# A hand-scheduled single-core kernel for causal attention, layernorm, top-k routed FFN and second layernorm, with per-engine queues sorted by position keys

A Trainium2 kernel in raw Bass, reviewed for correctness before it was run.

## The reference

~~~python
import numpy as np
import jax
import jax.numpy as jnp
def _softmax(x, axis=-1):
    return jax.nn.softmax(x, axis=axis)
def _gelu(x):
    return jax.nn.gelu(x, approximate=True)
def _silu(x):
    return jax.nn.silu(x)
def _sigmoid(x):
    return jax.nn.sigmoid(x)
def _layernorm(x, axis=-1, eps=1e-05):
    m = jnp.mean(x, axis=axis, keepdims=True)
    v = jnp.var(x, axis=axis, keepdims=True)
    return (x - m) / jnp.sqrt(v + eps)
def _scatter_add(tgt, idx, src, axis=0):
    return tgt.at[idx].add(src)
def _segment_sum(src, seg, n):
    return jax.ops.segment_sum(src, seg, n)
kernel_name = 'mk_seq_postln_d1_jaxref_r4_cfb98f'
def setup_inputs(seed: int=0):
    np.random.seed(seed)
    _w = jnp.asarray
    def _L0_attn_setup():
        import jax, jax.numpy as jnp
        import numpy as np
        B, T, C = (8, 512, 256)
        key = jax.random.key(seed)
        ks = jax.random.split(key, 5)
        s_in = 1.0 / np.sqrt(C)
        s3 = 1.0 / np.sqrt(3 * C)
        return {'x': jax.random.normal(ks[0], (B, T, C), dtype=jnp.float32), 'w_attn': jax.random.normal(ks[1], (C, 3 * C), dtype=jnp.float32) * s_in, 'b_attn': jnp.zeros((3 * C,), dtype=jnp.float32), 'w_proj': jax.random.normal(ks[2], (C, C), dtype=jnp.float32) * s_in, 'b_proj': jnp.zeros((C,), dtype=jnp.float32)}
    _L0_attn_in = _L0_attn_setup()
    def _L0_ffn_setup():
        import jax, jax.numpy as jnp
        import numpy as np
        CAPACITY_RATIO = 0.75
        key = jax.random.key(seed)
        k1, k2, k3 = jax.random.split(key, 3)
        B, L, D = (4, 2048, 256)
        x = jax.random.normal(k1, (B, L, D), dtype=jnp.float32)
        w_router = jax.random.normal(k2, (D,), dtype=jnp.float32) * 0.02
        w_block = jax.random.normal(k3, (D, D), dtype=jnp.float32) * 0.02
        return {'x': x, 'w_router': w_router, 'w_block': w_block}
    _L0_ffn_in = _L0_ffn_setup()
    _d = {'L0_attn_x': _L0_attn_in['x'], 'L0_attn_w_attn': _L0_attn_in['w_attn'], 'L0_attn_b_attn': _L0_attn_in['b_attn'], 'L0_attn_w_proj': _L0_attn_in['w_proj'], 'L0_attn_b_proj': _L0_attn_in['b_proj'], 'L0_ffn_w_router': _L0_ffn_in['w_router'], 'L0_ffn_w_block': _L0_ffn_in['w_block']}
    _x0 = _d['L0_attn_x']
    _d['L0_attn_x'] = jax.random.normal(jax.random.fold_in(jax.random.key(seed), 1), (2, 4096, 256), dtype=_x0.dtype)
    del _x0
    return _d
def reference(L0_attn_x, L0_attn_w_attn, L0_attn_b_attn, L0_attn_w_proj, L0_attn_b_proj, L0_ffn_w_router, L0_ffn_w_block):
    def _L0_attn_ref(x, w_attn, b_attn, w_proj, b_proj):
        import jax, jax.numpy as jnp
        import numpy as np
        B, T, C = (8, 512, 256)
        Bv, Tv, Cv = x.shape
        qkv = x @ w_attn + b_attn
        q, k, v = jnp.split(qkv, 3, axis=-1)
        mask = jnp.where(jnp.tril(jnp.ones((Tv, Tv), dtype=jnp.bool_)), 0.0, -10000000000.0)
        attn = jnp.einsum('btc,bsc->bts', q, k) / jnp.sqrt(jnp.float32(Cv)) + mask
        attn = jax.nn.softmax(attn, axis=-1)
        out = jnp.einsum('bts,bsc->btc', attn, v)
        return out @ w_proj + b_proj
    def _L0_ffn_ref(x, w_router, w_block):
        import jax, jax.numpy as jnp
        import numpy as np
        CAPACITY_RATIO = 0.75
        B, L, D = x.shape
        k = max(1, int(L * CAPACITY_RATIO))
        scores = jnp.einsum('bld,d->bl', x, w_router)
        _, top_idx = jax.lax.top_k(scores, k)
        selected = jnp.take_along_axis(x, top_idx[:, :, None], axis=1)
        processed = jax.nn.gelu(jnp.einsum('bkd,de->bke', selected, w_block))
        batch_idx = jnp.arange(B)[:, None]
        out = x.at[batch_idx, top_idx].set(processed)
        return out
    x = L0_attn_x
    x = _layernorm(x + _L0_attn_ref(x, L0_attn_w_attn, L0_attn_b_attn, L0_attn_w_proj, L0_attn_b_proj), axis=-1)
    x = _layernorm(x + _L0_ffn_ref(x, L0_ffn_w_router, L0_ffn_w_block), axis=-1)
    return x
_drawn_inputs = setup_inputs
def setup_inputs(seed=0):
    import zlib
    import numpy as np
    out = dict(_drawn_inputs(seed))
    spreads = {'L0_attn_b_attn': (0.0, 0.1), 'L0_attn_b_proj': (0.0, 0.1)}
    factors = {}
    for name, (base, spread) in spreads.items():
        noise = np.random.default_rng([zlib.crc32(name.encode()), seed]).standard_normal(out[name].shape)
        drawn = base * np.exp(spread * noise) if base else spread * noise
        out[name] = jnp.asarray(drawn.astype(out[name].dtype))
    for name, factor in factors.items():
        out[name] = (out[name] * factor).astype(out[name].dtype)
    return out
~~~

## The kernel

A first version; none has passed the check yet.

The kernel computes the whole block on one core. It folds the query and key weights into one matrix `A`, folds the output projection into the values, and keeps fp32 accuracy by splitting operands into float32r high and low parts. `pe_order` fixes one interleaving of projections, score blocks and probability-value products. Every other engine's work gets a key relative to those positions, and each queue is sorted by key. The top 75% of tokens is found by a radix search over the score bits. Each batch's FFN pass then reuses the score ring and the PSUM banks.

~~~python
from contextlib import ExitStack
import numpy as np
import concourse.bass as bass
from concourse import mybir
F32 = mybir.dt.float32
F32R = mybir.dt.float32r
BF16 = mybir.dt.bfloat16
I32 = mybir.dt.int32
U32 = mybir.dt.uint32
ALU = mybir.AluOpType
ACT = mybir.ActivationFunctionType
AX = mybir.AxisListType
P = 128
B, T, C = 2, 4096, 256
CC = C // P
GQ = 256
QT = GQ // P
NG = T // GQ
NT = T // P
VW = C + 2
TOPK = max(1, int(T * 0.75))
EPS = 1e-5
SCALE = 1.0 / float(np.sqrt(C))
MASKED = -1e10 / SCALE
NSB = 3
NR = 20
NPB = 2
LEAD = 18
RADIX = 16
def pe_order(b):
    scores, pv = [("proj", b, 0)], []
    for g in range(NG):
        for j in [g] + list(range(g)):
            scores.append(("s", b, g, j))
            pv.append(("pv", b, g, j))
        scores.append(("mt", b, g))
        if g + 1 < NG:
            scores.append(("proj", b, g + 1))
        scores.append(("mb", b, g))
    out, done_pv, lead, mb_done = [], 0, 0, -1
    si = 0
    while si < len(scores) or done_pv < len(pv):
        nxt = scores[si] if si < len(scores) else None
        nextpv = pv[done_pv] if done_pv < len(pv) else None
        can_pv = nextpv is not None and nextpv[2] <= mb_done
        can_s = nxt is not None
        if can_s and nxt[0] == "s":
            can_s = lead < LEAD and (nextpv is None or nxt[2] < nextpv[2] + 2)
        if can_s and nxt[0] == "proj":
            can_s = nextpv is None or nxt[2] < nextpv[2] + 3
        if can_s and nxt[0] == "mb":
            can_s = nextpv is None or nxt[2] < nextpv[2] + 2
        last_was_s = bool(out) and out[-1][0] == "s"
        ahead = lead - (nextpv[2] + 1 if nextpv else 0)
        take_s = can_s and (not can_pv or nxt[0] != "s" or not last_was_s or ahead < 2)
        if take_s:
            out.append(nxt)
            si += 1
            if nxt[0] == "s":
                lead += 1
            if nxt[0] == "mb":
                mb_done = nxt[2]
        else:
            assert can_pv
            out.append(nextpv)
            done_pv += 1
            lead -= 1
    return out
def program(nc, x, xt, w_attn_t, b_attn, w_proj, b_proj, w_router, w_block, out):
    steps = [s for b in range(B) for s in pe_order(b)]
    pos = {s: float(n) for n, s in enumerate(steps)}
    pairs = [s[1:] for s in steps if s[0] == "s"]
    pair_no = {p: n for n, p in enumerate(pairs)}
    pv_list = [s[1:] for s in steps if s[0] == "pv"]
    assert pairs == pv_list
    NP = len(pairs)
    fills = []
    for s in steps:
        if s[0] == "proj":
            fills += [("q", *s[1:])] + [("v", *s[1:], t) for t in range(QT)]
        elif s[0] == "s":
            fills.append(s)
    fill_no = {f: n for n, f in enumerate(fills)}
    diag_no = {p: n for n, p in enumerate([p for p in pairs if p[1] == p[2]])}
    off_no = {p: n for n, p in enumerate([p for p in pairs if p[1] != p[2]])}
    gid = lambda b, g: b * NG + g
    vid = lambda b, g, t: gid(b, g) * QT + t
    x_rows = x.rearrange("b (n p) c -> b p n c", p=P)
    out_rows = out.rearrange("b (n p) c -> b p n c", p=P)
    xt_rows = xt.rearrange("b (k p) t -> b p k t", p=P)
    wt_rows = w_attn_t.rearrange("(s k p) c -> s p k c", p=P, k=CC)
    bias_cols = b_attn.rearrange("(s k p) -> p s k", p=P, k=CC)
    ctx = ExitStack()
    with ctx:
        sb = lambda name, shape, dt=F32: ctx.enter_context(nc.sbuf_tensor(name, shape, dt))
        psum = lambda name: ctx.enter_context(nc.psum_tensor(name, [P, 512], F32))
        sem = lambda name: ctx.enter_context(nc.semaphore(name))
        f32 = lambda ap: ap.bitcast(F32)
        x1_dram = nc.dram_tensor("x1_scratch", (B, T, C), F32, kind="Internal").ap()
        x1_rows = x1_dram.rearrange("b (n p) c -> b p n c", p=P)
        xT = [sb("xT_hi", [P, CC, T], F32R), sb("xT_lo", [P, CC, T], F32R)]
        V = [sb("V_hi", [P, NT, VW], F32R), sb("V_lo", [P, NT, C], F32R)]
        ring = sb("ring", [P, NR, 512])
        pexp = [sb("pexp_hi", [P, NPB, 512], F32R), sb("pexp_lo", [P, NPB, 512], F32R)]
        qT = [sb("qT_hi", [P, 2, CC, GQ], F32R), sb("qT_lo", [P, 2, CC, GQ], F32R)]
        xraw = sb("xraw", [P, 2, CC, GQ])
        A = [sb("A_hi", [P, CC, C], F32R), sb("A_lo", [P, CC, C], F32R)]
        WV = [sb("WV_hi", [P, CC, VW], F32R), sb("WV_lo", [P, CC, VW], F32R)]
        WB = [sb("WB_hi", [P, CC, C], F32R), sb("WB_lo", [P, CC, C], F32R)]
        runmax = sb("runmax", [P, 512])
        foldmax = sb("foldmax", [P, GQ])
        maxdiag = sb("maxdiag", [P, QT, P])
        maxrow = sb("maxrow", [P, 2, GQ])
        xres = sb("xres", [P, 2, QT, C])
        sqscr = sb("sqscr", [P, C])
        mask = sb("mask", [P, QT, GQ])
        ident = sb("ident", [P, P])
        ones = sb("ones", [P, P])
        tri_bf = sb("tri_bf", [P, P], BF16)
        ones_bf = sb("ones_bf", [P, P], BF16)
        b_tot = sb("b_tot", [P, C])
        wr = sb("wr", [P, C])
        bcols = sb("bcols", [P, 3, CC])
        bq_wide, bv_wide = (ring[:, 5, n * C:(n + 1) * C].rearrange("p (k m) -> p k m", k=CC) for n in range(2))
        bp_row = sb("bp_row", [1, C])
        ucol = sb("ucol", [P, CC])
        bqbk = sb("bqbk", [P, 1])
        row_const = sb("row_const", [P, NT])
        mcol = sb("mcol", [P, 3, QT])
        rsum = sb("rsum", [P, QT])
        bnst = sb("bnst", [P, QT, 6])
        mv = sb("mv", [P, 2, QT, 2])
        half = sb("half", [P, QT])
        rstd = sb("rstd", [P, 6, QT])
        score = sb("score", [P, NT])
        keyi = sb("keyi", [P, 3, NT], I32)
        keyf = sb("keyf", [P, 4, NT])
        jtab = sb("jtab", [P, RADIX])
        cand = sb("cand", [P, RADIX])
        cmp = sb("cmp", [P, RADIX, NT], BF16)
        cnt = sb("cnt", [P, 2, RADIX])
        base = sb("base", [P, 20])
        gteq = sb("gteq", [P, 2, NT], BF16)
        tie = sb("tie", [P, 5, NT])
        zero_nt = sb("zero_nt", [P, NT])
        sel = sb("sel", [P, NT])
        unsel = sb("unsel", [P, NT])
        sbank = [psum(f"sbank{n}") for n in range(NSB)]
        misc = psum("misc")
        obank = [[psum(f"obank{n}{t}") for t in range(QT)] for n in range(2)]
        mt_ps = misc[:, 0:GQ].rearrange("p (t k) -> p t k", t=QT)
        mb_ps = misc[:, GQ:2 * GQ]
        ld_w, ld_ffw = sem("ld_w"), sem("ld_ffw")
        ld_xt = [sem("ld_xt0"), sem("ld_xt1")]
        ld_x = [sem("ld_x0"), sem("ld_x1")]
        st_x1 = [sem("st_x1_0"), sem("st_x1_1")]
        ld_f = [sem("ld_f0"), sem("ld_f1")]
        st_o = [sem("st_o0"), sem("st_o1")]
        g_const, g_wide, v_const = sem("g_const"), sem("g_wide"), sem("v_const")
        p_prep, v_prep, v_prephi = sem("p_prep"), sem("v_prep"), sem("v_prephi")
        a_xhi, g_xlo = sem("a_xhi"), sem("g_xlo")
        p_fill = sem("p_fill")
        a_qhi, v_qlo, a_vhi, v_vlo = sem("a_qhi"), sem("v_qlo"), sem("a_vhi"), sem("v_vlo")
        v_rc = sem("v_rc")
        a_copy, v_mask, v_max = sem("a_copy"), sem("v_mask"), sem("v_max")
        v_fold, p_mt, v_mc, v_diag, p_mb, a_mb = (sem("v_fold"), sem("p_mt"), sem("v_mc"), sem("v_diag"),
                                                  sem("p_mb"), sem("a_mb"))
        v_z, a_exp, a_hi, v_lo, p_pv = sem("v_z"), sem("a_exp"), sem("a_hi"), sem("v_lo"), sem("p_pv")
        g_xres, v_rs, v_h, v_bn, v_mv, g_rstd, g_step, v_x1, v_sc = (
            sem("g_xres"), sem("v_rs"), sem("v_h"), sem("v_bn"), sem("v_mv"), sem("g_rstd"), sem("g_step"),
            sem("v_x1"), sem("v_sc"))
        v_srch, v_cmp, p_cnt, v_sel, p_tie = sem("v_srch"), sem("v_cmp"), sem("p_cnt"), sem("v_sel"), sem("p_tie")
        p_xt, a_fhi, v_flo, p_ff, a_gelu = sem("p_xt"), sem("a_fhi"), sem("v_flo"), sem("p_ff"), sem("a_gelu")
        a_keep, v_h2, v_bn2, v_mv2, g_rstd2, v_out = (sem("a_keep"), sem("v_h2"), sem("v_bn2"), sem("v_mv2"),
                                                      sem("g_rstd2"), sem("v_out"))
        queue = {e: [] for e in ("pe", "act", "dve", "pool", "sp")}
        def at(engine, key, make):
            queue[engine].append((key, len(queue[engine]), make))
        def freed(eng, n):
            kind, *who = fills[n]
            if kind == "q":
                eng.wait_ge(v_qlo, gid(*who) + 1)
            elif kind == "v":
                eng.wait_ge(v_rc, vid(*who) + 1)
                eng.wait_ge(v_vlo, vid(*who) + 1)
            elif who[1] == who[2]:
                eng.wait_ge(v_mask, diag_no[tuple(who)] + 1)
            else:
                eng.wait_ge(a_copy, off_no[tuple(who)] + 1)
        def bank_of(f):
            return sbank[fill_no[f] % NSB]
        def split3(eng, o, lhs, rhs, chunks, first=True, last=True):
            todo = [(lh, rh, k) for k in range(chunks) for lh, rh in ((0, 0), (0, 1), (1, 0))]
            for n, (lh, rh, k) in enumerate(todo):
                mm = eng.matmul(o, lhs(lh, k), rhs(rh, k), start=first and n == 0,
                                stop=last and n == len(todo) - 1)
            return mm
        slot = lambda n: ring[:, n % NR, :]
        slot3 = lambda n: ring[:, n % NR, :].rearrange("p (t q) -> p t q", t=QT)
        def project(b, g):
            G, key = gid(b, g), pos[("proj", b, g)]
            cols = slice(g * GQ, (g + 1) * GQ)
            def load(sp):
                if G >= 2:
                    sp.wait_ge(a_xhi, G - 1)
                    sp.wait_ge(g_xlo, G - 1)
                sp.dma_start(xraw[:, G % 2], xt_rows[b][:, :, cols]).then_inc(ld_xt[G % 2], 16)
            at("sp", key - 12, load)
            def x_free(eng):
                if b:
                    eng.wait_ge(p_fill, fill_no[("s", b - 1, NG - 1, NG - 2)] + 1)
            def xhi(act):
                act.wait_ge(ld_xt[G % 2], 16 * (G // 2 + 1))
                x_free(act)
                act.copy(xT[0][:, :, cols], xraw[:, G % 2]).then_inc(a_xhi, 1)
            at("act", key - 3, xhi)
            def xlo(pool):
                pool.wait_ge(a_xhi, G + 1)
                pool.tensor_tensor(xT[1][:, :, cols], xraw[:, G % 2], f32(xT[0][:, :, cols]),
                                   ALU.subtract).then_inc(g_xlo, 1)
            at("pool", key - 3, xlo)
            def pe(pe):
                pe.wait_ge(a_xhi, G + 1)
                pe.wait_ge(g_xlo, G + 1)
                n = fill_no[("q", b, g)]
                if n >= NSB:
                    freed(pe, n - NSB)
                o = bank_of(("q", b, g)).rearrange("p (m q) -> p m q", m=CC)
                for m in range(CC):
                    mm = split3(pe, o[:, m], lambda h, k: A[h][:, k, m * P:(m + 1) * P],
                                lambda h, k: xT[h][:, k, cols], CC)
                mm.then_inc(p_fill, 1)
                for t in range(QT):
                    tile = slice(g * GQ + t * P, g * GQ + (t + 1) * P)
                    n = fill_no[("v", b, g, t)]
                    if n >= NSB:
                        freed(pe, n - NSB)
                    split3(pe, bank_of(("v", b, g, t))[:, 0:VW], lambda h, k: xT[h][:, k, tile],
                           lambda h, k: WV[h][:, k, :], CC).then_inc(p_fill, 1)
            at("pe", key, pe)
            def qhi(act):
                act.wait_ge(p_fill, fill_no[("q", b, g)] + 1)
                if G >= 2:
                    act.wait_ge(p_mt, G - 1)
                o = bank_of(("q", b, g))
                for m in range(CC):
                    act.activation(qT[0][:, G % 2, m], o[:, m * GQ:(m + 1) * GQ], ACT.Identity,
                                   bias=ucol[:, m:m + 1]).then_inc(a_qhi, 1)
            at("act", key + .1, qhi)
            def qlo(dve):
                dve.wait_ge(a_qhi, CC * (G + 1))
                o = bank_of(("q", b, g))
                for m in range(CC):
                    op = dve.scalar_tensor_tensor(out=qT[1][:, G % 2, m], in0=o[:, m * GQ:(m + 1) * GQ],
                                                  scalar=ucol[:, m:m + 1], in1=f32(qT[0][:, G % 2, m]),
                                                  op0=ALU.add, op1=ALU.subtract)
                op.then_inc(v_qlo, 1)
            at("dve", key + .1, qlo)
            for t in range(QT):
                tile, i = g * QT + t, vid(b, g, t)
                def vhi(act, t=t, tile=tile):
                    act.wait_ge(p_fill, fill_no[("v", b, g, t)] + 1)
                    if b:
                        act.wait_ge(p_pv, pair_no[(b - 1, NG - 1, g)] + 1)
                    act.copy(V[0][:, tile, 0:C], bank_of(("v", b, g, t))[:, 0:C]).then_inc(a_vhi, 1)
                at("act", key + .2 + .1 * t, vhi)
                def vlo(dve, t=t, tile=tile, i=i):
                    dve.wait_ge(a_vhi, i + 1)
                    o = bank_of(("v", b, g, t))
                    dve.tensor_tensor(V[1][:, tile, :], o[:, 0:C], f32(V[0][:, tile, 0:C]),
                                      ALU.subtract).then_inc(v_vlo, 1)
                    dve.tensor_scalar(row_const[:, tile:tile + 1], o[:, C:C + 1], bqbk[:, 0:1], None,
                                      ALU.add).then_inc(v_rc, 1)
                at("dve", key + .2 + .1 * t, vlo)
        def scores(b, g, j):
            n, key = pair_no[(b, g, j)], pos[("s", b, g, j)]
            G, f = gid(b, g), ("s", b, g, j)
            diag = j == g
            def pe(pe):
                if diag:
                    pe.wait_ge(v_qlo, G + 1)
                if fill_no[f] >= NSB:
                    freed(pe, fill_no[f] - NSB)
                o = bank_of(f).rearrange("p (t q) -> p t q", t=QT)
                for t in range(QT):
                    keys = slice((QT * j + t) * P, (QT * j + t + 1) * P)
                    mm = split3(pe, o[:, t], lambda h, k: xT[h][:, k, keys],
                                lambda h, k: qT[h][:, G % 2, k], CC)
                mm.then_inc(p_fill, 1)
            at("pe", key, pe)
            def slot_free(eng):
                if n >= NR:
                    eng.wait_ge(v_lo, n - NR + 1)
            if diag:
                def copy(dve):
                    dve.wait_ge(p_fill, fill_no[f] + 1)
                    slot_free(dve)
                    dve.tensor_tensor(slot(n), bank_of(f)[:, :], mask[:, :, :].rearrange("p t q -> p (t q)"),
                                      ALU.add).then_inc(v_mask, 1)
                at("dve", key + .2, copy)
            else:
                def copy(act):
                    act.wait_ge(p_fill, fill_no[f] + 1)
                    slot_free(act)
                    act.copy(slot(n), bank_of(f)[:, :]).then_inc(a_copy, 1)
                at("act", key + .2, copy)
                def running(dve):
                    dve.wait_ge(a_copy, off_no[(b, g, j)] + 1)
                    if j == 0:
                        dve.wait_ge(v_mask, diag_no[(b, g, g)] + 1)
                        if G >= 1:
                            dve.wait_ge(v_fold, G)
                    else:
                        dve.wait_ge(v_max, off_no[(b, g, j)])
                    before = slot(pair_no[(b, g, g)]) if j == 0 else runmax[:, :]
                    dve.tensor_tensor(runmax[:, :], slot(n), before, ALU.max).then_inc(v_max, 1)
                at("dve", key + 1.2, running)
        def row_max(b, g):
            G = gid(b, g)
            kt, kb = pos[("mt", b, g)], pos[("mb", b, g)]
            def fold(dve):
                if g:
                    dve.wait_ge(v_max, off_no[(b, g, g - 1)] + 1)
                    src = runmax[:, :]
                else:
                    dve.wait_ge(v_mask, diag_no[(b, g, g)] + 1)
                    src = slot(pair_no[(b, g, g)])
                if G >= 1:
                    dve.wait_ge(p_mt, G)
                dve.tensor_tensor(foldmax[:, :], src[:, 0:GQ], src[:, GQ:2 * GQ], ALU.max).then_inc(v_fold, 1)
            at("dve", kt + .35, fold)
            def mt(pe):
                pe.wait_ge(v_fold, G + 1)
                if G >= 1:
                    pe.wait_ge(a_mb, G)
                for t in range(QT):
                    mm = pe.transpose(mt_ps[:, t], foldmax[:, t * P:(t + 1) * P], ident[:, :])
                mm.then_inc(p_mt, 1)
            at("pe", kt, mt)
            def reduce(dve):
                dve.wait_ge(p_mt, G + 1)
                dve.tensor_reduce(mcol[:, 0, :], mt_ps[:, :, :], AX.X, ALU.max).then_inc(v_mc, 1)
                dve.wait_ge(v_mc, 3 * G + 1)
                dve.wait_ge(v_rc, vid(b, g, QT - 1) + 1)
                rc = row_const[:, g * QT:(g + 1) * QT]
                dve.tensor_tensor(mcol[:, 1, :], mcol[:, 0, :], rc, ALU.add).then_inc(v_mc, 1)
                dve.wait_ge(v_mc, 3 * G + 2)
                dve.tensor_tensor(mcol[:, 2, :], mcol[:, 1, :], rc, ALU.subtract).then_inc(v_mc, 1)
                dve.wait_ge(v_mc, 3 * G + 3)
                if G >= 1:
                    dve.wait_ge(p_mb, G)
                dve.tensor_tensor(maxdiag[:, :, :], ident[:, None, :].broadcast_to([P, QT, P]),
                                  mcol[:, 2, :, None].broadcast_to([P, QT, P]), ALU.mult).then_inc(v_diag, 1)
            at("dve", kt + .5, reduce)
            def mb(pe):
                pe.wait_ge(v_diag, G + 1)
                pe.matmul(mb_ps, ones[:, :], maxdiag[:, :, :].rearrange("p t q -> p (t q)"),
                          start=True, stop=True).then_inc(p_mb, 1)
            at("pe", kb, mb)
            def mcopy(act):
                act.wait_ge(p_mb, G + 1)
                if G >= 2:
                    pb, pg = divmod(G - 2, NG)
                    act.wait_ge(v_z, pair_no[(pb, pg, max(pg - 1, 0))] + 1)
                act.copy(maxrow[:, G % 2], mb_ps).then_inc(a_mb, 1)
            at("act", kb + .3, mcopy)
        def pv_key(n):
            return pos[("pv", *pairs[max(n, 0)])]
        def softmax_pv(b, g, j):
            n, G = pair_no[(b, g, j)], gid(b, g)
            kpv, kmb = pos[("pv", b, g, j)], pos[("mb", b, g)]
            def z(dve):
                dve.wait_ge(a_mb, G + 1)
                if j == g:
                    dve.wait_ge(v_mask, diag_no[(b, g, j)] + 1)
                    dve.wait_ge(v_fold, G + 1)
                dve.wait_ge(v_max, off_no[(b, g, g - 1)] + 1) if g else None
                dve.tensor_tensor(slot3(n), slot3(n), maxrow[:, G % 2, None, :].broadcast_to([P, QT, GQ]),
                                  ALU.subtract).then_inc(v_z, 1)
            zkey = max(kmb + .4, pv_key(n - 3) if n >= 3 else 0)
            at("dve", zkey, z)
            def exp(act):
                act.wait_ge(v_z, n + 1)
                act.activation(slot(n), slot(n), ACT.Exp, scale=SCALE).then_inc(a_exp, 1)
            at("act", zkey + .05, exp)
            def hi(act):
                act.wait_ge(a_exp, n + 1)
                if n >= NPB:
                    act.wait_ge(p_pv, n - NPB + 1)
                act.copy(pexp[0][:, n % NPB], slot(n)).then_inc(a_hi, 1)
            hkey = max(zkey + .06, pv_key(n - NPB) + .5 if n >= NPB else 0)
            at("act", hkey, hi)
            def lo(dve):
                dve.wait_ge(a_hi, n + 1)
                dve.tensor_tensor(pexp[1][:, n % NPB], slot(n), f32(pexp[0][:, n % NPB]),
                                  ALU.subtract).then_inc(v_lo, 1)
            at("dve", hkey + .01, lo)
            def pe(pe):
                pe.wait_ge(a_hi, n + 1)
                pe.wait_ge(v_lo, n + 1)
                if j == g:
                    pe.wait_ge(v_vlo, vid(b, g, QT - 1) + 1)
                    if G >= 2:
                        pe.wait_ge(v_h, QT * (G - 1))
                last_j = g - 1 if g else 0
                for t in range(QT):
                    for kt in range(QT):
                        if j == g and kt > t:
                            continue
                        q = slice(kt * GQ + t * P, kt * GQ + (t + 1) * P)
                        first = j == g and kt == 0
                        last = j == last_j and (kt == QT - 1 or (j == g and kt == t))
                        o = obank[G % 2][t]
                        hi_, lo_ = pexp[0][:, n % NPB, q], pexp[1][:, n % NPB, q]
                        vh, vl = V[0][:, QT * j + kt, :], V[1][:, QT * j + kt, :]
                        pe.matmul(o[:, 0:VW], hi_, vh, start=first, stop=False)
                        pe.matmul(o[:, 0:C], hi_, vl, start=False, stop=False)
                        mm = pe.matmul(o[:, 0:VW], lo_, vh, start=False, stop=last)
                mm.then_inc(p_pv, 1)
            at("pe", kpv, pe)
        def inv_sqrt(pool, var, step0, done):
            v, y, a = rstd[:, 0, :], rstd[:, 1, :], rstd[:, 3, :]
            n = [step0]
            def link(op):
                n[0] += 1
                op.then_inc(g_step, 1)
                pool.wait_ge(g_step, n[0])
            link(pool.tensor_scalar(v, var, EPS, 1.0, ALU.add, ALU.mult))
            link(pool.tensor_tensor(y, v, half[:, :], ALU.pow))
            link(pool.tensor_tensor(a, y, y, ALU.mult))
            link(pool.tensor_tensor(a, a, v, ALU.mult))
            link(pool.tensor_scalar(a, a, -0.5, 1.5, ALU.mult, ALU.add))
            pool.tensor_tensor(rstd[:, done[1], :], y, a, ALU.mult).then_inc(done[0], 1)
            return n[0]
        RSTD_STEPS = 5
        ln_no = [0]
        def attention_out(b, g):
            G = gid(b, g)
            n = pair_no[(b, g, g - 1 if g else 0)]
            key = pv_key(n)
            r = xres[:, G % 2]
            def load(sp):
                if G >= 2:
                    sp.wait_ge(st_x1[G % 2], 16 * (G // 2))
                    sp.wait_ge(v_sc, QT * (G - 1))
                sp.dma_start(r, x_rows[b][:, g * QT:(g + 1) * QT, :]).then_inc(ld_x[G % 2], 16)
            at("sp", pos[("s", b, g, g)], load)
            def residual(pool):
                pool.wait_ge(ld_x[G % 2], 16 * (G // 2 + 1))
                pool.tensor_tensor(r, r, b_tot[:, None, :].broadcast_to([P, QT, C]), ALU.add).then_inc(g_xres, 1)
            at("pool", pos[("s", b, g, g)] + .1, residual)
            def evac(dve):
                dve.wait_ge(p_pv, n + 1)
                for t in range(QT):
                    o = obank[G % 2][t]
                    dve.reciprocal(rsum[:, t:t + 1], o[:, C:C + 1]).then_inc(v_rs, 1)
                dve.wait_ge(g_xres, G + 1)
                for t in range(QT):
                    o = obank[G % 2][t]
                    dve.wait_ge(v_rs, G * QT + t + 1)
                    dve.scalar_tensor_tensor(out=r[:, t], in0=o[:, 0:C], scalar=rsum[:, t:t + 1], in1=r[:, t],
                                             op0=ALU.mult, op1=ALU.add).then_inc(v_h, 1)
                for t in range(QT):
                    dve.wait_ge(v_h, G * QT + t + 1)
                    dve.bn_stats(bnst[:, t, :], r[:, t]).then_inc(v_bn, 1)
                for t in range(QT):
                    dve.wait_ge(v_bn, G * QT + t + 1)
                    dve.bn_aggr(mv[:, 0, t, :], bnst[:, t, :]).then_inc(v_mv, 1)
            at("dve", key + .6, evac)
            step0 = ln_no[0] * RSTD_STEPS
            ln_no[0] += 1
            def istd(pool):
                pool.wait_ge(v_mv, QT * (G + 1))
                if G >= 1:
                    pool.wait_ge(v_x1, QT * G)
                inv_sqrt(pool, mv[:, 0, :, 1], step0, (g_rstd, 2))
            at("pool", key + .7, istd)
            def norm(dve):
                dve.wait_ge(g_rstd, G + 1)
                for t in range(QT):
                    dve.tensor_scalar(r[:, t], r[:, t], mv[:, 0, t, 0:1], rstd[:, 2, t:t + 1],
                                      ALU.subtract, ALU.mult).then_inc(v_x1, 1)
                for t in range(QT):
                    dve.wait_ge(v_x1, G * QT + t + 1)
                    dve.wait_ge(v_sc, G * QT + t) if G * QT + t else None
                    if b and g == 0 and t == 0:
                        dve.wait_ge(v_srch, SEARCH_STEPS * b)
                    dve.tensor_tensor_reduce(sqscr[:, :], r[:, t], wr[:, :], 1.0, 0.0, ALU.mult, ALU.add,
                                             score[:, g * QT + t:g * QT + t + 1]).then_inc(v_sc, 1)
            at("dve", key + 2.6, norm)
            def store(sp):
                sp.wait_ge(v_x1, QT * (G + 1))
                sp.dma_start(x1_rows[b][:, g * QT:(g + 1) * QT, :], r).then_inc(st_x1[G % 2], 16)
            at("sp", key + 2.7, store)
        ROUNDS = 4
        SEARCH_STEPS = 8 + 3 + 2 * ROUNDS * 4 + 9
        def search(b, key):
            last_key = key
            s0 = b * SEARCH_STEPS
            cnt0 = b * 2 * ROUNDS
            def dve_part(dve):
                n = [s0]
                def link(op):
                    n[0] += 1
                    op.then_inc(v_srch, 1)
                    dve.wait_ge(v_srch, n[0])
                dve.wait_ge(v_sc, QT * NG * (b + 1))
                bits = score[:, :].bitcast(I32)
                link(dve.tensor_scalar(keyi[:, 0], bits, 31, -2147483648, ALU.arith_shift_right, ALU.bitwise_or))
                link(dve.tensor_tensor(keyi[:, 1], bits, keyi[:, 0], ALU.bitwise_xor))
                link(dve.tensor_scalar(keyi[:, 0].bitcast(U32), keyi[:, 1].bitcast(U32), 16, None,
                                       ALU.logical_shift_right))
                link(dve.tensor_scalar(keyi[:, 2], keyi[:, 1], 65535, None, ALU.bitwise_and))
                link(dve.tensor_copy(keyf[:, 0], keyi[:, 0]))
                link(dve.tensor_scalar(keyf[:, 1], keyi[:, 2], 1.0, None, ALU.add))
                link(dve.memset(base[:, 0:1], 0.0))
                link(dve.memset(base[:, 10:11], 1.0))
                col = 0
                for part in range(2):
                    keys = keyf[:, 0] if part == 0 else keyf[:, 3]
                    col = 10 * part
                    if part == 1:
                        high = base[:, ROUNDS:ROUNDS + 1]
                        link(dve.scalar_tensor_tensor(out=keyf[:, 2], in0=keyf[:, 0], scalar=high,
                                                      in1=keyf[:, 1], op0=ALU.is_equal, op1=ALU.mult))
                        link(dve.tensor_scalar(keyf[:, 3], keyf[:, 0], high, 131072.0, ALU.is_gt, ALU.mult))
                        link(dve.tensor_tensor(keyf[:, 3], keyf[:, 3], keyf[:, 2], ALU.add))
                    for r in range(ROUNDS):
                        step = float(RADIX ** (ROUNDS - 1 - r))
                        now, nxt = base[:, col + r:col + r + 1], base[:, col + r + 1:col + r + 2]
                        link(dve.tensor_scalar(cand[:, :], jtab[:, :], step, now, ALU.mult, ALU.add))
                        c = cnt0 + part * ROUNDS + r
                        if c:
                            dve.wait_ge(p_cnt, c)
                        dve.tensor_tensor(cmp[:, :, :], keys[:, None, :].broadcast_to([P, RADIX, NT]),
                                          cand[:, :, None].broadcast_to([P, RADIX, NT]),
                                          ALU.is_ge).then_inc(v_cmp, 1)
                        dve.wait_ge(p_cnt, c + 1)
                        link(dve.tensor_reduce(cnt[:, 0, :], obank[0][0][:, :].rearrange("p (j i) -> p j i", j=RADIX),
                                               AX.X, ALU.add))
                        link(dve.tensor_scalar(cnt[:, 1, :], cnt[:, 0, :], float(TOPK), 0.0, ALU.is_ge, ALU.add,
                                               accum_out=base[:, col + 6:col + 7]))
                        link(dve.tensor_scalar(nxt, base[:, col + 6:col + 7], step, now, ALU.mult, ALU.add))
                thr = base[:, 10 + ROUNDS:11 + ROUNDS]
                link(dve.tensor_scalar(gteq[:, 0], keyf[:, 3], thr, None, ALU.is_gt))
                dve.tensor_scalar(gteq[:, 1], keyf[:, 3], thr, None, ALU.is_equal).then_inc(v_sel, 1)
                dve.wait_ge(p_tie, b + 1)
                tot, within = obank[0][0][:, 0:2 * NT], obank[0][1][:, 0:NT]
                link(dve.tensor_reduce(base[:, 19:20], tot[:, 0:NT], AX.X, ALU.add))
                link(dve.tensor_tensor_scan(tie[:, 0], zero_nt[:, :], tot[:, NT:2 * NT], 0.0, ALU.add, ALU.add))
                link(dve.tensor_tensor(tie[:, 1], tie[:, 0], tot[:, NT:2 * NT], ALU.subtract))
                link(dve.tensor_tensor(tie[:, 2], tie[:, 1], within, ALU.add))
                link(dve.tensor_scalar(tie[:, 3], tie[:, 2], base[:, 19:20], float(TOPK), ALU.add, ALU.is_lt))
                link(dve.tensor_tensor(tie[:, 4], tie[:, 3], gteq[:, 1], ALU.mult))
                link(dve.tensor_tensor(sel[:, :], tie[:, 4], gteq[:, 0], ALU.add))
                link(dve.tensor_scalar(unsel[:, :], sel[:, :], -1.0, 2.0, ALU.mult, ALU.add))
                assert n[0] == s0 + SEARCH_STEPS, n[0] - s0
            at("dve", key, dve_part)
            def pe_part(pe):
                pe.wait_ge(v_h, QT * NG * (b + 1))
                for c in range(cnt0, cnt0 + 2 * ROUNDS):
                    pe.wait_ge(v_cmp, c + 1)
                    pe.matmul(obank[0][0][:, :], ones_bf[:, :], cmp[:, :, :].rearrange("p j i -> p (j i)"),
                              start=True, stop=True).then_inc(p_cnt, 1)
                pe.wait_ge(v_sel, b + 1)
                pe.matmul(obank[0][0][:, 0:2 * NT], ones_bf[:, :], gteq[:, :, :].rearrange("p a i -> p (a i)"),
                          start=True, stop=True)
                pe.matmul(obank[0][1][:, 0:NT], tri_bf[:, :], gteq[:, 1], start=True, stop=True).then_inc(p_tie, 1)
            at("pe", last_key, pe_part)
        fx = [ring[:, 0], ring[:, 1]]
        fg = [ring[:, 2], ring[:, 3]]
        fk = [ring[:, 4], ring[:, 5]]
        def ffn(b, g, key):
            G = gid(b, g)
            e = G % 2
            xrow = fx[e].rearrange("p (t c) -> p t c", t=QT)
            grow = fg[e].rearrange("p (t c) -> p t c", t=QT)
            krow = fk[e].rearrange("p (t c) -> p t c", t=QT)
            xps, fps = obank[1][e], sbank[e]
            key = key + g
            def load(sp):
                sp.wait_ge(st_x1[0], 16 * NG * (b + 1) // 2)
                sp.wait_ge(st_x1[1], 16 * NG * (b + 1) // 2)
                if g < 2:
                    sp.wait_ge(v_lo, NP * (b + 1) // B)
                else:
                    sp.wait_ge(p_xt, G - 1)
                    sp.wait_ge(a_keep, QT * (G - 1))
                sp.dma_start(xrow, x1_rows[b][:, g * QT:(g + 1) * QT, :]).then_inc(ld_f[e], 16)
            at("sp", key - 1, load)
            def pe_t(pe):
                pe.wait_ge(ld_f[e], 16 * (G // 2 + 1))
                if g < 2:
                    pe.wait_ge(v_h, QT * NG * (b + 1))
                else:
                    pe.wait_ge(v_flo, G - 1)
                for k in range(CC):
                    for t in range(QT):
                        mm = pe.transpose(xps[:, k * GQ + t * P:k * GQ + (t + 1) * P],
                                          xrow[:, t, k * P:(k + 1) * P], ident[:, :])
                mm.then_inc(p_xt, 1)
            at("pe", key, pe_t)
            def fhi(act):
                act.wait_ge(p_xt, G + 1)
                if g < 2:
                    act.wait_ge(p_pv, NP * (b + 1) // B)
                else:
                    act.wait_ge(p_ff, G - 1)
                act.copy(pexp[0][:, e], xps[:, :]).then_inc(a_fhi, 1)
            at("act", key + .1, fhi)
            def flo(dve):
                dve.wait_ge(a_fhi, G + 1)
                dve.tensor_tensor(pexp[1][:, e], xps[:, :], f32(pexp[0][:, e]), ALU.subtract).then_inc(v_flo, 1)
            at("dve", key + .1, flo)
            def pe_f(pe):
                pe.wait_ge(v_flo, G + 1)
                if g >= 2:
                    pe.wait_ge(a_gelu, G - 1)
                for t in range(QT):
                    mm = split3(pe, fps[:, t * C:(t + 1) * C],
                                lambda h, k: pexp[h][:, e, k * GQ + t * P:k * GQ + (t + 1) * P],
                                lambda h, k: WB[h][:, k, :], CC)
                mm.then_inc(p_ff, 1)
            at("pe", key + 1.5, pe_f)
            def gelu(act):
                act.wait_ge(p_ff, G + 1)
                if g >= 2:
                    act.wait_ge(st_o[e], 16 * (G // 2))
                act.activation(fg[e], fps[:, :], ACT.Gelu_apprx_tanh).then_inc(a_gelu, 1)
            at("act", key + 1.6, gelu)
            def keep(act):
                act.wait_ge(v_srch, SEARCH_STEPS * (b + 1))
                if g >= 2:
                    act.wait_ge(v_h2, QT * (G - 1))
                for t in range(QT):
                    i = g * QT + t
                    act.activation(krow[:, t], xrow[:, t], ACT.Copy, scale=unsel[:, i:i + 1]).then_inc(a_keep, 1)
            at("act", key + 1.7, keep)
            def stats(dve):
                dve.wait_ge(a_gelu, G + 1)
                for t in range(QT):
                    i = g * QT + t
                    dve.wait_ge(a_keep, G * QT + t + 1)
                    dve.scalar_tensor_tensor(out=grow[:, t], in0=grow[:, t], scalar=sel[:, i:i + 1],
                                             in1=krow[:, t], op0=ALU.mult, op1=ALU.add).then_inc(v_h2, 1)
                for t in range(QT):
                    dve.wait_ge(v_h2, G * QT + t + 1)
                    dve.bn_stats(bnst[:, t, :], grow[:, t]).then_inc(v_bn2, 1)
                for t in range(QT):
                    dve.wait_ge(v_bn2, G * QT + t + 1)
                    if g >= 2 and t == 0:
                        dve.wait_ge(v_out, QT * (G - 1))
                    dve.bn_aggr(mv[:, e, t, :], bnst[:, t, :]).then_inc(v_mv2, 1)
            at("dve", key + 1.7, stats)
            step0 = ln_no[0] * RSTD_STEPS
            ln_no[0] += 1
            def istd(pool):
                pool.wait_ge(v_mv2, QT * (G + 1))
                if g >= 2:
                    pool.wait_ge(v_out, QT * (G - 1))
                inv_sqrt(pool, mv[:, e, :, 1], step0, (g_rstd2, 4 + e))
            at("pool", key + 1.8, istd)
            def norm(dve):
                dve.wait_ge(g_rstd2, G + 1)
                for t in range(QT):
                    dve.tensor_scalar(grow[:, t], grow[:, t], mv[:, e, t, 0:1], rstd[:, 4 + e, t:t + 1],
                                      ALU.subtract, ALU.mult).then_inc(v_out, 1)
            at("dve", key + 2.75, norm)
            def store(sp):
                sp.wait_ge(v_out, QT * (G + 1))
                sp.dma_start(out_rows[b][:, g * QT:(g + 1) * QT, :], grow).then_inc(st_o[e], 16)
            at("sp", key + 2.8, store)
        shift = 40.0
        per_batch = len(steps) / B
        for s in list(pos):
            pos[s] += s[1] * shift
        for b in range(B):
            for g in range(NG):
                project(b, g)
                for j in [g] + list(range(g)):
                    scores(b, g, j)
                row_max(b, g)
                for j in [g] + list(range(g)):
                    softmax_pv(b, g, j)
                attention_out(b, g)
            end = pv_key(pair_no[(b, NG - 1, NG - 2)])
            search(b, end + 3)
            for g in range(NG):
                ffn(b, g, end + 4)
        for q in queue.values():
            q.sort(key=lambda e: e[:2])
        block = ctx.enter_context(nc.Block())
        wq_t, wk_t, wv_t, wp, wb = (ring[:, n, :].rearrange("p (k c) -> p k c", k=CC) for n in range(5))
        small = misc[:, 0:8]
        @block.sync
        def _(sp):
            for n, dst in enumerate((wq_t, wk_t, wv_t)):
                sp.dma_start(dst, wt_rows[n]).then_inc(ld_w, 16)
            sp.dma_start(wp, w_proj.rearrange("(k p) c -> p k c", p=P)).then_inc(ld_w, 16)
            with nc.allow_non_contiguous_dma("the biases as columns, once"):
                sp.dma_start(bcols[:, :, :], bias_cols).then_inc(ld_w, 16)
            sp.dma_start(bp_row[:, :], b_proj.rearrange("(a c) -> a c", a=1)).then_inc(ld_w, 16)
            sp.dma_start(wb, w_block.rearrange("(k p) c -> p k c", p=P)).then_inc(ld_ffw, 16)
            sp.dma_start(wr[:, :], w_router.rearrange("(a c) -> a c", a=1).broadcast_to([P, C])).then_inc(ld_ffw, 16)
            for _, _, make in queue["sp"]:
                make(sp)
            for n in range(2):
                sp.wait_ge(st_o[n], 16 * B * NG // 2)
                sp.wait_ge(st_x1[n], 16 * B * NG // 2)
        @block.gpsimd
        def _(pool):
            pool.memset(ident[:, :], 0.0).then_inc(g_const, 1)
            pool.memset(mask[:, :, :], 0.0).then_inc(g_const, 1)
            pool.memset(ones[:, :], 1.0).then_inc(g_const, 1)
            pool.memset(tri_bf[:, :], 1.0).then_inc(g_const, 1)
            pool.memset(ones_bf[:, :], 1.0).then_inc(g_const, 1)
            pool.memset(half[:, :], -0.5).then_inc(g_const, 1)
            pool.memset(zero_nt[:, :], 0.0).then_inc(g_const, 1)
            pool.iota(keyi[:, 0, 0:RADIX], [[1, RADIX]], base=1, channel_multiplier=0).then_inc(g_const, 1)
            pool.wait_ge(g_const, 8)
            pool.affine_select(out=ident[:, :], in_=ident[:, :], compare_op=ALU.not_equal, fill=1.0, base=0,
                               pattern=[[-1, P]], channel_multiplier=1).then_inc(g_const, 1)
            pool.affine_select(out=mask[:, :, :], in_=mask[:, :, :], compare_op=ALU.is_ge, fill=MASKED, base=0,
                               pattern=[[-P, QT], [1, GQ]], channel_multiplier=-1).then_inc(g_const, 1)
            pool.affine_select(out=tri_bf[:, :], in_=tri_bf[:, :], compare_op=ALU.is_gt, fill=0.0, base=0,
                               pattern=[[1, P]], channel_multiplier=-1).then_inc(g_const, 1)
            pool.tensor_copy(jtab[:, :], keyi[:, 0, 0:RADIX]).then_inc(g_const, 1)
            pool.wait_ge(ld_w, 16 * 6)
            pool.tensor_copy(bq_wide[:, :, :], bcols[:, 0, :, None].broadcast_to([P, CC, P])).then_inc(g_wide, 1)
            pool.tensor_copy(bv_wide[:, :, :], bcols[:, 2, :, None].broadcast_to([P, CC, P])).then_inc(g_wide, 1)
            pool.wait_ge(v_prep, 1)
            for _, _, make in queue["pool"]:
                make(pool)
        @block.tensor
        def _(pe):
            pe.wait_ge(ld_w, 16 * 6)
            pe.wait_ge(g_wide, 2)
            pe.wait_ge(g_const, 12)
            for m in range(CC):
                for k in range(CC):
                    pe.matmul(sbank[0][:, m * C:(m + 1) * C], wq_t[:, k, m * P:(m + 1) * P], wk_t[:, k, :],
                              start=k == 0, stop=k == CC - 1)
            for m in range(CC):
                for k in range(CC):
                    pe.matmul(sbank[1][:, m * C:(m + 1) * C], wv_t[:, k, m * P:(m + 1) * P], wp[:, k, :],
                              start=k == 0, stop=k == CC - 1)
            for k in range(CC):
                pe.matmul(sbank[2][:, 0:C], bv_wide[:, k, :], wp[:, k, :], start=k == 0, stop=False)
            pe.matmul(sbank[2][:, 0:C], ones[0:1, :], bp_row[:, :], start=False, stop=True)
            for m in range(CC):
                for k in range(CC):
                    pe.matmul(small[:, m:m + 1], wk_t[:, k, m * P:(m + 1) * P], bcols[:, 0, k:k + 1],
                              start=k == 0, stop=k == CC - 1)
                for k in range(CC):
                    pe.matmul(small[:, 2 + m:3 + m], wq_t[:, k, m * P:(m + 1) * P], bcols[:, 1, k:k + 1],
                              start=k == 0, stop=k == CC - 1)
            for k in range(CC):
                mm = pe.matmul(small[:, 4:5], bq_wide[:, k, :], bcols[:, 1, k:k + 1], start=k == 0, stop=k == CC - 1)
            mm.then_inc(p_prep, 1)
            pe.wait_ge(v_prep, 1)
            for _, _, make in queue["pe"]:
                make(pe)
        @block.vector
        def _(dve):
            dve.memset(f32(V[0][:, :, C:VW]), 1.0).then_inc(v_const, 1)
            dve.wait_ge(v_const, 1)
            dve.wait_ge(p_prep, 1)
            dve.wait_ge(ld_ffw, 32)
            dve.tensor_copy(A[0][:, :, :], sbank[0][:, :].rearrange("p (m c) -> p m c", m=CC)).then_inc(v_prephi, 1)
            dve.tensor_copy(WV[0][:, :, 0:C], sbank[1][:, :].rearrange("p (m c) -> p m c", m=CC)).then_inc(v_prephi, 1)
            row_w = small[:, 2:4, None].broadcast_to([P, CC, VW - C])
            dve.tensor_copy(WV[0][:, :, C:VW], row_w).then_inc(v_prephi, 1)
            dve.tensor_copy(WB[0][:, :, :], wb).then_inc(v_prephi, 1)
            dve.tensor_copy(b_tot[:, :], sbank[2][:, 0:C]).then_inc(v_prephi, 1)
            dve.tensor_copy(ucol[:, :], small[:, 0:CC]).then_inc(v_prephi, 1)
            dve.tensor_copy(bqbk[:, :], small[:, 4:5]).then_inc(v_prephi, 1)
            dve.wait_ge(v_prephi, 7)
            dve.tensor_tensor(A[1][:, :, :], sbank[0][:, :].rearrange("p (m c) -> p m c", m=CC), f32(A[0][:, :, :]),
                              ALU.subtract).then_inc(v_prephi, 1)
            dve.tensor_tensor(WV[1][:, :, 0:C], sbank[1][:, :].rearrange("p (m c) -> p m c", m=CC),
                              f32(WV[0][:, :, 0:C]), ALU.subtract).then_inc(v_prephi, 1)
            dve.tensor_tensor(WV[1][:, :, C:VW], row_w, f32(WV[0][:, :, C:VW]), ALU.subtract).then_inc(v_prephi, 1)
            dve.tensor_tensor(WB[1][:, :, :], wb, f32(WB[0][:, :, :]), ALU.subtract).then_inc(v_prephi, 1)
            dve.wait_ge(v_prephi, 11)
            dve.nop().then_inc(v_prep, 1)
            for _, _, make in queue["dve"]:
                make(dve)
        @block.scalar
        def _(act):
            act.wait_ge(v_prep, 1)
            for _, _, make in queue["act"]:
                make(act)
def kernel(L0_attn_x, L0_attn_w_attn, L0_attn_b_attn, L0_attn_w_proj, L0_attn_b_proj, L0_ffn_w_router,
           L0_ffn_w_block):
    import concourse.bacc as bacc
    from concourse.bass_utils import run_bass_kernel_spmd
    x = np.ascontiguousarray(L0_attn_x)
    arrays = {
        "x": x,
        "xt": np.ascontiguousarray(x.transpose(0, 2, 1)),
        "w_attn_t": np.ascontiguousarray(np.asarray(L0_attn_w_attn).T),
        "b_attn": np.ascontiguousarray(L0_attn_b_attn),
        "w_proj": np.ascontiguousarray(L0_attn_w_proj),
        "b_proj": np.ascontiguousarray(L0_attn_b_proj),
        "w_router": np.ascontiguousarray(L0_ffn_w_router),
        "w_block": np.ascontiguousarray(L0_ffn_w_block),
    }
    nc = bacc.Bacc("TRN2", target_bir_lowering=False, num_devices=1, dynamic_dma_scratch_size=1024)
    args = [nc.dram_tensor(n, a.shape, mybir.dt.from_np(a.dtype), kind="ExternalInput").ap()
            for n, a in arrays.items()]
    out = nc.dram_tensor("out", (B, T, C), F32, kind="ExternalOutput").ap()
    program(nc, *args, out)
    r = run_bass_kernel_spmd(nc, [arrays], core_ids=[0])
    return r.results[0]["out"]
~~~

## The check

The check is the build for the chip, then a run in the instruction-level simulator with its race detector on. The run must end, and the outputs must be finite and agree with the reference within bounds. The ways it can end:

A. it passes
B. a data race: two accesses to the same memory (SBUF, PSUM or DRAM) that nothing orders, a PSUM bank conflict among them
C. a semaphore race: a wait that different increments can meet, or an increment or clear that is not ordered with a wait and can change what the wait sees
D. deadlock or hang: instructions wait on each other for ever, whether the build finds the cycle, the simulator stops, or the run times out
E. NaN or inf turns up in an output or on the way
F. wrong values: finite, but they differ from the reference by more than the check allows
G. a read of memory that was never written or still holds another tile's data, or an access out of bounds
H. the build refuses the kernel: no space, an operand or instruction that the hardware rules do not allow, or a check of the builder such as low-precision accumulation
I. the chip stops the program with an error

## The review, before the run

**Least trusted: the order of SP's own queue.** SP runs its list in key order, and a `wait_ge` holds everything behind it. Three kinds of entry share it in the attention phase: the `xraw` load at `key - 12`, the residual load at `pos[("s", b, g, g)]`, and the x1 store at `key + 2.7`, where `key` is the position of the group's last PV.

The residual load for G >= 2 starts with `sp.wait_ge(st_x1[G % 2], 16 * (G // 2))`. It therefore needs the store of group G-2, which SP itself must issue, so that store must sort earlier.

Tracing `pe_order` for batch 0:
- Positions 0 to 4 are proj0, s(0,0), mt0, proj1, mb0.
- Positions 5 to 9 are s(1,1), s(1,0), mt1, proj2, mb1.
- At 10, s(2,2) is refused because `nxt[2] < nextpv[2] + 2` reads 2 < 2, so pv(0,0) is taken.
- At 11, `nextpv` is pv(1,1). The test reads 2 < 3 and the last step was a PV, so s(2,2) is taken.

The store of group 0 has key 10 + 2.7 = 12.7, and the load of group 2 has key 11. After `q.sort(key=lambda e: e[:2])` the load comes first. It waits for `st_x1[0] >= 16`, and only the stores of even groups raise that semaphore. All of them are behind it on SP.

Group 3 repeats this: pv(1,0) is at 18, s(3,3) at 19, and the store of group 1 at 20.7. No other engine issues these stores. SP stops, `g_xres` never reaches 3, DVE blocks in `evac` of group 2, and the other engines follow.

**Score banks.** Each fill waits in `freed` for the consumer of the fill three earlier. For q and v fills, DVE waits for ACT (`a_qhi`, `a_vhi`), so the two never read one bank together. Safe.

**misc bank.** The transposes wait `a_mb >= G`, the reduce waits `p_mt`, the broadcast matmul waits `v_diag`, and the copy waits `p_mb`. This is strictly serial. Safe.

**obank.** The first PV of G waits `v_h >= QT * (G - 1)`. Search waits for all `v_h` of the batch. Batch 1 is ordered after the search through `v_lo`, which DVE raises later. Safe.

**Ring, pexp, qT, maxrow.** Reuse waits `v_lo` at n-20, `p_pv` at n-2, `p_mt` at G-2, and the last `v_z` of G-2. Counts match.

**Ring across batches: doubtful.** FFN output sits in ring 2 and 3. The stores of FFN groups 14 and 15 are not awaited before batch 1 overwrites those slots at n = 142 and 143, because `slot_free` only waits `v_lo`. ACT's next `st_o` wait is in `gelu` at G = 18. This is a real unordered pair, but it lies far beyond the point where SP stops.

**FFN queues.** The load, transpose, matmul, gelu and store orders for groups 0 to 4 show no cycle. For example, `gelu` of group 2 needs the group 0 store, which follows only loads that can complete.

**Search.** There are 8 + 3 + 32 + 9 = 52 links, equal to `SEARCH_STEPS`. Key order, the 1..16 digits, and tie ranking with strict `tri_bf` are right. `2 - sel` gives 2x for unselected tokens and x plus gelu for selected ones.

**Attention numerics.** Masked scores underflow to zero. The row terms dropped from the scores cancel in softmax. The ones columns in `V_hi` give the row sums. PV accumulation opens each bank with one `start`.

**Space.** SBUF comes to about 226.9 KB per partition. The Trainium skill's SBUF page gives 224 KiB active, and 1 KiB is reserved here for DMA scratch, so it fits narrowly. PSUM uses exactly 8 banks. Some build risk remains from the f32-view memset feeding float32r matmuls and from the integer immediates.

**Initialisation.** Weights, constants and ring reuse at startup are ordered through `ld_w`, `g_const`, `p_prep` and `v_prep`. Safe.

Chances: A 3%, B 6%, C 2%, D 78%, E 1%, F 2%, G 1%, H 6%, I 1%.

Forecast: D

## The result

The version deadlocked.

~~~text
DeadlockException: Deadlock detected!
simulate(): machine quiescent with 13 timeline(s) still parked — deadlock:
  core 0 I-10879: parked on SemWait { wait: SyncWait { sync_type: semaphore, id: 121, ant_name: Some("a_qhi"), wait_mode: sem_ge_imm, wait_value: Some(8), wait_reg: None }, receive_overhead_ns: 7 }
  core 0 I-10880: parked on DeviceAcquire { device: Engine { engine: DVE, component: WAIT_STAGE }, role: OTHER, parts: DeviceParts { mask: 65535, mode: 0 } }
  core 0 I-10882: parked on DeviceAcquire { device: Engine { engine: DVE, component: WAIT_STAGE }, role: OTHER, parts: DeviceParts { mask: 65535, mode: 0 } }
  core 0 I-10883: parked on DeviceAcquire { device: Engine { engine: DVE, component: WAIT_STAGE }, role: OTHER, parts: DeviceParts { mask: 65535, mode: 0 } }
  core 0 I-10885: parked on DeviceAcquire { device: Engine { engine: DVE, component: WAIT_STAGE }, role: OTHER, parts: DeviceParts { mask: 65535, mode: 0 } }
  core 0 I-10886: parked on DeviceAcquire { device: Engine { engine: DVE, component: WAIT_STAGE }, role: OTHER, parts: DeviceParts { mask: 65535, mode: 0 } }
  core 0 I-10889: parked on DeviceAcquire { device: Engine { engine: DVE, component: WAIT_STAGE }, role: OTHER, parts: DeviceParts { mask: 65535, mode: 0 } }
  core 0 I-15441: parked on SemWait { wait: SyncWait { sync_type: semaphore, id: 120, ant_name: Some("p_fill"), wait_mode: sem_ge_imm, wait_value: Some(16), wait_reg: None }, receive_overhead_ns: 4 }
  core 0 I-1749: parked on SemWait { wait: SyncWait { sync_type: semaphore, id: 119, ant_name: Some("g_xlo"), wait_mode: sem_ge_imm, wait_value: Some(4), wait_reg: None }, receive_overhead_ns: 12 }
  core 0 I-578: parked on SemWait { wait: SyncWait { sync_type: semaphore, id: 104, ant_name: Some("ld_x0"), wait_mode: sem_ge_imm, wait_value: Some(32), wait_reg: None }, receive_overhead_ns: 35 }
  core 0 I-580: parked on DeviceAcquire { device: Engine { engine: Pool, component: WAIT_STAGE }, role: OTHER, parts: DeviceParts { mask: 65535, mode: 0 } }
  core 0 I-582: parked on DeviceAcquire { device: Engine { engine: Pool, component: WAIT_STAGE }, role: OTHER, parts: DeviceParts { mask: 65535, mode: 0 } }
  core 0 I-71: parked on SemWait { wait: SyncWait { sync_type: semaphore, id: 106, ant_name: Some("st_x1_0"), wait_mode: sem_ge_imm, wait_value: Some(16), wait_reg: None }, receive_overhead_ns: 0 }
  Core 0: SP waits for an instruction of its own.
[cut]
~~~

## The repair

A later version passed the same check. Against the failing version:

~~~diff
--- before.py
+++ after.py
@@ -366,6 +366,10 @@
             at("act", kb + .3, mcopy)
         def pv_key(n):
             return pos[("pv", *pairs[max(n, 0)])]
+        def out_key(G):
+            b, g = divmod(G, NG)
+            now = pv_key(pair_no[(b, g, g - 1 if g else 0)])
+            return max(now, out_key(G - 2) + 3.2) if G >= 2 else now
         def softmax_pv(b, g, j):
             n, G = pair_no[(b, g, j)], gid(b, g)
             kpv, kmb = pos[("pv", b, g, j)], pos[("mb", b, g)]
@@ -437,18 +441,19 @@
         def attention_out(b, g):
             G = gid(b, g)
             n = pair_no[(b, g, g - 1 if g else 0)]
-            key = pv_key(n)
+            key = out_key(G)
+            load_key = max(pos[("s", b, g, g)], out_key(G - 2) + 3 if G >= 2 else 0)
             r = xres[:, G % 2]
             def load(sp):
                 if G >= 2:
                     sp.wait_ge(st_x1[G % 2], 16 * (G // 2))
                     sp.wait_ge(v_sc, QT * (G - 1))
                 sp.dma_start(r, x_rows[b][:, g * QT:(g + 1) * QT, :]).then_inc(ld_x[G % 2], 16)
-            at("sp", pos[("s", b, g, g)], load)
+            at("sp", load_key, load)
             def residual(pool):
                 pool.wait_ge(ld_x[G % 2], 16 * (G // 2 + 1))
                 pool.tensor_tensor(r, r, b_tot[:, None, :].broadcast_to([P, QT, C]), ALU.add).then_inc(g_xres, 1)
-            at("pool", pos[("s", b, g, g)] + .1, residual)
+            at("pool", load_key + .1, residual)
             def evac(dve):
                 dve.wait_ge(p_pv, n + 1)
                 for t in range(QT):
~~~

## Which parts matter

Each of these was run through the same check:

- only the part of the repair at lines 369 to 369 (from `def softmax_pv(b, g, j):`) of the failing version: deadlocked, as before
- the repair without its part at lines 447 to 447 (from `at("sp", pos[("s", b, g, g)], load)`) of the failing version: deadlocked, as before
- the repair without its part at lines 451 to 451 (from `at("pool", pos[("s", b, g, g)] + .1, residual)`) of the failing version: passed the check

## Why

**The fault.** The residual load of a group sorts ahead of the store it waits for, on the same engine. Both are made in `attention_out`. The load is placed by `at("sp", pos[("s", b, g, g)], load)` and the store by `at("sp", key + 2.7, store)`, where `key` is the position of the group's last PV. For G >= 2 the load begins with `sp.wait_ge(st_x1[G % 2], 16 * (G // 2))`, and only SP's own stores raise `st_x1`.

**The numbers.** `pe_order` for batch 0 gives pv(0,0) at position 10 and s(2,2) at 11. The store of group 0 therefore has key 12.7 and the load of group 2 has key 11. The store is appended first, but `q.sort(key=lambda e: e[:2])` puts the load first.

SP executes its list in order. The load waits for `st_x1[0]` to reach 16, and every even-group store stands behind it. This is I-71, parked on `st_x1_0` with value 16. The tool says the same: "SP waits for an instruction of its own."

**How the rest stops.** Each value in the message can be counted out:
- Pool reaches the residual of G = 2 (key 11.1), which waits for `ld_x0` >= 16 * (2 // 2 + 1) = 32. The `xlo` of G = 3 (key 16 - 3 = 13) stands behind it.
- PE reaches the projection of group 3 at position 16 and waits for `g_xlo` >= 4, which that `xlo` would give.
- ACT reaches `qhi` of group 3. Its fill is number 15, so it waits for `p_fill` >= 16, which PE has not given.
- DVE reaches `qlo` of group 3 and waits for `a_qhi` >= CC * 4 = 8, which ACT has not given.

The only cycle is inside SP; the other four engines are blocked behind it. Group 0's data need not have been late. Its `istd` (Pool, 10.7) and `norm` (DVE, 12.6) sort before the points where those engines stopped.

**What repairs it.** `load_key` is at least `out_key(G - 2) + 3`, and the store of G-2 has key `out_key(G - 2) + 2.7`. Using `load_key` for the SP entry puts every load after the store it needs. For G = 2 the key becomes 13, behind 12.7. This is a cure: the order of issue changes and no wait is removed.

The runs agree:
- Without the change to the SP line, the kernel still deadlocks.
- The part that only defines `out_key` also deadlocks, since nothing calls it.
- Without the change to the Pool line, the kernel passes.

The Pool line is not needed because of `nxt[2] < nextpv[2] + 2`. That rule makes s(g,g) come at least one position after the last PV of group g-2. The old residual key is then at least 1.1 past that PV, behind `istd` of G-2 at 0.7. Pool may wait there, but it holds back nothing that the store needs.

`key = out_key(G)` appears to change no key. Within a batch, the last PVs of groups g-2 and g are at least 5 positions apart: groups g-1 and g have g and g+1 PVs, and g is at least 2. Across the batches the shift of 40 is added. So the floor of 3.2 never applies. No run isolates this line.

**Not settled.** The message is cut, so any further tool text is unknown. No run gives a version with only `load_key` and the SP line.

## On a chip

It would hang on a chip too: SP would wait for ever on a semaphore that only its own later stores raise. The Trainium skill's page "Debugging Trainium Hangs" names an unsatisfiable set of semaphore waits as a cause of kernel hangs, and its overview gives each engine its own instruction stream and program counter; no chip run is shown.

## The review in hindsight

The review was right, and the deciding step was to compare sort keys within one engine's queue: "the store of group 0 has key 10 + 2.7 = 12.7, and the load of group 2 has key 11". Tracing `pe_order` to position 11 gave both numbers, and the wait it quoted is the one SP parked on.

Its account of the aftermath is wrong: "DVE blocks in `evac` of group 2". That entry has key 28.6, since pv(2,1) is at 28. Pool's `xlo` of group 3 (key 13) sits behind the blocked residual (11.1), so PE, ACT and DVE stop at the projection of group 3, around 16. Sorting Pool's list as well would have shown this.

The review also called the FFN stores of groups 14 and 15 against the ring "a real unordered pair". The repair leaves those lines alone and the repaired version passed with the race detector on, so that claim was too firm. Whether anything orders the two is not settled.

## What to carry to other kernels

When instructions are sorted into per-engine queues by computed keys, take every wait and find the increment that meets it. If the same engine issues that increment, it must stand before the wait in that engine's sorted list, whatever order the code appended them in. Work the first reuse of a double buffer through with real numbers, because that is where a load first waits for an earlier store. To predict where the other engines stop, sort their queues too and look at what stands behind the first blocked entry.
